# A change to a kernel

A Trainium2 kernel in raw Bass. Each change is traced through the code before it is run; then its result is given, and at the end why.

## The kernel

This version passes the check below.

~~~python
import concourse.bass as bass
from concourse import mybir
from contextlib import ExitStack
P = 128
QUAD = 32
def dlrm_tower_kernel(nc, dense, ids, tables, W1, b1, W2, b2, W3, y):
    fp32, fp32r, fp16, i32 = mybir.dt.float32, mybir.dt.float32r, mybir.dt.float16, mybir.dt.int32
    ALU = mybir.AluOpType
    ACT = mybir.ActivationFunctionType
    B, D = dense.shape
    F = len(tables)
    N = F + 1
    H1, H2 = W2.shape
    TILES = B // P
    PAIRS = TILES // 2
    PAIR_ROWS = N * (N - 1) // 2
    LANES = P // QUAD
    MQ = -(-(N - 1) // LANES)
    UNITS = 4
    UG = P // LANES // UNITS
    BANK = 512
    HC1, HC2 = H1 // P, H2 // P
    LOOKUP = (13, 16, 19, 4, 11)
    GROUPS = ((0, 1, 2, 3), (5, 6, 7, 8), (20, 21, 22, 23), (9, 10, 14, 17), (12, 15, 18), (24, 25, 26))
    NG, GROUP, NL = len(GROUPS), len(GROUPS[0]), len(LOOKUP)
    assert sorted(LOOKUP + sum(GROUPS, ())) == list(range(N)) and GROUPS[0][0] == 0
    ROWS = tables[LOOKUP[0] - 1].shape[0]
    assert all(tables[n - 1].shape[0] == ROWS for n in LOOKUP)
    LC = -(-ROWS // P)
    LP = ROWS // LC
    assert LP * LC == ROWS
    JOBS = [(0, 1), (2,), (3,), (4,)]
    JOB_OF = {x: g for g, job in enumerate(JOBS) for x in job}
    SLOT = {x: job.index(x) for job in JOBS for x in job}
    assert sorted(JOB_OF) == list(range(NL))
    NJ = len(JOBS)
    SHARE = 8
    OHB = 4
    def runs(features):
        out, a = [], 0
        while a < len(features):
            e = a + 1
            step = features[e] - features[a] if e < len(features) else 1
            while e < len(features) and step > 0 and features[e] - features[e - 1] == step:
                e += 1
            out.append((a, features[a], features[e - 1] + 1, step if e > a + 1 else 1, e - a))
            a = e
        return out
    def columns(q):
        return min(MQ, N - 1 - MQ * q)
    def rows_of_chunk(mm):
        return QUAD * sum(mm < columns(q) for q in range(LANES))
    def pair_row(n, m):
        return D + n * (2 * N - n - 1) // 2 + (m - n - 1)
    pair_runs = []
    for n in range(N - 1):
        for q in range(LANES):
            lo = max(0, n - MQ * q)
            if lo < columns(q):
                pair_runs.append((n, lo, columns(q), q))
    def uses_of(jobs):
        first = [("T", 0, k) for k in range(NG)]
        second = [("T", 1, k) for k in range(NG)]
        if not jobs:
            return first + second
        return first + [("J", 0)] + second + [("J", g) for g in range(1, NJ)]
    PRO = [("J", g) for g in range(NJ)]
    STEADY = len(uses_of(True))
    assert len(PRO) % 2 == 0 and STEADY % 2 == 0
    ctx = ExitStack()
    with ctx:
        def sb(name, shape, dt=fp32):
            return ctx.enter_context(nc.sbuf_tensor(name, shape, dt))
        def pb(name, shape):
            return ctx.enter_context(nc.psum_tensor(name, shape, fp32))
        def sem(name):
            return ctx.enter_context(nc.semaphore(name))
        ident = sb("ident", [P, P])
        ident16 = sb("ident16", [P, P], fp16)
        w_dense = sb("w_dense", [D, H1])
        w_dense2 = sb("w_dense2", [D, H1])
        w_pair = sb("w_pair", [P, MQ, H1])
        w2_sb = sb("w2_sb", [P, HC1, H2])
        w3_sb = sb("w3_sb", [P, HC2])
        b1_sb = sb("b1_sb", [P, HC1])
        b2_sb = sb("b2_sb", [P, HC2])
        stage = sb("stage", [LP, 3, LC * D])
        tab_h = sb("tab_h", [LP, NL, LC, D])
        tab_l = sb("tab_l", [LP, NL, LC, D])
        row_i = sb("row_i", [LP, LC], i32)
        row = sb("row", [LP, LC])
        ids_all = sb("ids_all", [P, TILES, F], i32)
        ids16 = sb("ids16", [P, NL, TILES], fp16)
        onehot = sb("onehot", [LP, OHB, LC, 2 * P])
        stash = sb("stash", [D, NL, 2 * P])
        idx = sb("idx", [P, 2, F], i32)
        emb = sb("emb", [P, 2, NG, GROUP, D])
        featT = sb("featT", [D, 2, P, QUAD])
        denseT = sb("denseT", [D, 2, P])
        pairs = sb("pairs", [P, MQ, P])
        h1 = sb("h1", [P, HC1, P])
        h2 = sb("h2", [P, HC2, P])
        y_sb = sb("y_sb", [P, TILES])
        ps_t = pb("ps_t", [P, 2, BANK])
        ps_g = pb("ps_g", [P, 2, UG, P])
        ps_m = pb("ps_m", [P, BANK])
        ps_id = pb("ps_id", [P, 2, 2 * P])
        s_wd, s_wp, s_w2, s_ids = sem("s_wd"), sem("s_wp"), sem("s_w2"), sem("s_ids")
        s_stage = [sem(f"s_stage{x}") for x in range(3)]
        s_gather = [[sem(f"s_gather{b}_{k}") for k in range(NG)] for b in range(2)]
        s_idx = [sem(f"s_idx{b}") for b in range(2)]
        s_dense = [sem(f"s_dense{b}") for b in range(2)]
        s_open = sem("s_open")
        s_out = sem("s_out")
        s_zero, s_zero_feat, s_ident0, s_ident, s_ident16, s_row0, s_row, s_ids16, s_wsum = (
            sem(n) for n in ("s_zero", "s_zero_feat", "s_ident0", "s_ident", "s_ident16", "s_row0", "s_row",
                             "s_ids16", "s_wsum"))
        s_tab_h, s_tab_l = sem("s_tab_h"), sem("s_tab_l")
        s_tr, s_gram, s_p1, s_p2, s_py = (sem(n) for n in ("s_tr", "s_gram", "s_p1", "s_p2", "s_py"))
        s_id, s_looked = sem("s_id"), sem("s_looked")
        s_use_v, s_use_a, s_dt = sem("s_use_v"), sem("s_use_a"), sem("s_dt")
        s_onehot, s_placed = sem("s_onehot"), sem("s_placed")
        s_gram_v, s_gram_a = sem("s_gram_v"), sem("s_gram_a")
        s_h1, s_h2, s_y = sem("s_h1"), sem("s_h2"), sem("s_y")
        block = ctx.enter_context(nc.Block())
        dense_t = dense.rearrange("(p t) d -> t p d", t=TILES)
        ids_t = ids.rearrange("(p t) f -> t p f", t=TILES)
        def unit_move(u, j, q):
            c = columns(q)
            m0 = (N - 1) * j + MQ * q
            s0 = u * UG * LANES + j
            return (pairs[QUAD * q:QUAD * (q + 1), 0:c, s0:s0 + LANES * (UG - 1) + 1:LANES]
                    .rearrange("p m g -> p g m"),
                    ps_g[QUAD * j:QUAD * (j + 1), u % 2, :, m0:m0 + c])
        def group_moves(bank, b, k):
            return [(featT[:, b, :, f0:end:step].rearrange("p s f -> p f s"),
                     ps_t[:, bank, a * P:(a + n) * P].rearrange("p (f s) -> p f s", s=P))
                    for a, f0, end, step, n in runs(GROUPS[k])]
        def stash_moves(b):
            return [(featT[:, b, :, f0:end:step].rearrange("p s f -> p f s"),
                     stash[:, a:a + n, b * P:(b + 1) * P])
                    for a, f0, end, step, n in runs(LOOKUP)]
        def job_move(bank, g):
            n = len(JOBS[g])
            return (stash[:, JOBS[g][0]:JOBS[g][0] + n, :].rearrange("p x s -> p (x s)"),
                    ps_t[:, bank, 0:n * 2 * P])
        def all_pairs(eng, pair):
            pair(0, True, True)
            with eng.Fori(1, PAIRS - 1) as i:
                pair(i, False, True)
            pair(PAIRS - 1, False, False)
        def place(use, i, jobs):
            p = uses_of(jobs).index(use)
            return p % 2, len(PRO) // 2 + STEADY // 2 * i + p // 2
        def transposed(i, b, k):
            return (2 * i + b) * NG + k + 1
        def looked_up(g, r):
            return NL * r + JOBS[g][-1] + 1
        @block.sync
        def _(sp):
            def load_tile(i, b):
                sp.dma_start(idx[:, b, :], ids_t[2 * i + b]).then_inc(s_idx[b], 16)
                sp.dma_start(emb[:, b, 0, 0, :], dense_t[2 * i + b]).then_inc(s_dense[b], 16)
            def load_table(x):
                if x >= 3:
                    sp.wait_ge(s_tab_h, x - 2)
                    sp.wait_ge(s_tab_l, x - 2)
                sp.dma_start(stage[:, x % 3, :],
                             tables[LOOKUP[x] - 1].rearrange("(p c) d -> p (c d)", c=LC)).then_inc(s_stage[x % 3], 16)
            load_tile(0, 0)
            sp.dma_start(ids_all[:], ids.rearrange("(p t) f -> p t f", t=TILES)).then_inc(s_ids, 16)
            load_table(0)
            load_table(1)
            load_tile(0, 1)
            load_table(2)
            sp.dma_start(w_dense[:], W1[0:D, :]).then_inc(s_wd, 16)
            sp.dma_start(w_dense2[:], W1[D + PAIR_ROWS:D + PAIR_ROWS + D, :]).then_inc(s_wd, 16)
            sp.wait_ge(s_zero, 1)
            for z, (n, lo, hi, q) in enumerate(pair_runs):
                if z % SHARE == 0 and 3 + z // SHARE < NL:
                    load_table(3 + z // SHARE)
                r = pair_row(n, 1 + MQ * q + lo)
                part = QUAD * q + n
                sp.dma_start(w_pair[part:part + 1, lo:hi, :],
                             W1[r:r + hi - lo, :].rearrange("(a r) h -> a r h", a=1)).then_inc(s_wp, 16)
            sp.dma_start(w2_sb[:], W2.rearrange("(c p) n -> p c n", p=P)).then_inc(s_w2, 16)
            with nc.allow_non_contiguous_dma(reason="bias and last-layer vectors, 4 bytes a partition"):
                sp.dma_start(b1_sb[:], b1.rearrange("(c p) -> p c", p=P)).then_inc(s_w2, 16)
                sp.dma_start(b2_sb[:], b2.rearrange("(c p) -> p c", p=P)).then_inc(s_w2, 16)
                sp.dma_start(w3_sb[:], W3.rearrange("(c p) o -> p (c o)", p=P)).then_inc(s_w2, 16)
            def pair(i, jobs):
                for b in range(2):
                    sp.wait_ge(s_tr, transposed(i - 1, b, NG - 1))
                    load_tile(i, b)
            with sp.Fori(1, PAIRS) as i:
                pair(i, True)
            sp.wait_ge(s_y, TILES)
            sp.dma_start(y.rearrange("(p t) o -> p (t o)", t=TILES), y_sb[:]).then_inc(s_out, 16)
            sp.wait_ge(s_out, 16)
        @block.gpsimd
        def _(pool):
            pool.memset(ident[:], 0.0).then_inc(s_ident0, 1)
            pool.wait_ge(s_ident0, 1)
            pool.affine_select(out=ident[:], in_=ident[:], compare_op=ALU.not_equal, fill=1.0, base=0,
                               pattern=[[-1, P]], channel_multiplier=1).then_inc(s_ident, 1)
            pool.iota(row_i[:], pattern=[[1, LC]], base=0, channel_multiplier=LC).then_inc(s_row0, 1)
            pool.memset(w_pair[:], 0.0).then_inc(s_zero, 1)
            def tile(i, b):
                pool.wait_ge(s_idx[b], 16 * (i + 1))
                pool.sem_inc(s_open, 1)
                for k in range(NG):
                    for x, n in enumerate(GROUPS[k]):
                        if n:
                            pool.indirect_dma_start(
                                emb[:, b, k, x, :], None, tables[n - 1][:, :],
                                bass.IndirectOffsetOnAxis(ap=idx[:, b, n - 1:n], axis=0),
                            ).then_inc(s_gather[b][k], 16)
            for b in range(2):
                tile(0, b)
            with pool.Fori(1, PAIRS) as i:
                for b in range(2):
                    tile(i, b)
        @block.vector
        def _(dve):
            nc.vector.memset(featT[:, :, :, N:QUAD], 0.0).then_inc(s_zero_feat, 1)
            dve.wait_ge(s_row0, 1)
            nc.vector.tensor_copy(row[:], row_i[:]).then_inc(s_row, 1)
            dve.wait_ge(s_ident, 1)
            nc.vector.tensor_copy(ident16[:], ident[:]).then_inc(s_ident16, 1)
            dve.wait_ge(s_ids, 16)
            for x, n in enumerate(LOOKUP):
                nc.vector.tensor_copy(ids16[:, x, :], ids_all[:, :, n - 1]).then_inc(s_ids16, 1)
            dve.wait_ge(s_row, 1)
            def one_hots(x, r):
                dve.wait_ge(s_id, NJ * r + JOB_OF[x] + 1)
                before = NL * r + x - OHB + 1 if x >= OHB else NL * (r - 1) + (x + OHB if x + OHB < NL else x) + 1
                if x >= OHB or not (isinstance(r, int) and r == 0):
                    dve.wait_ge(s_looked, before)
                for c in range(LC):
                    last = nc.vector.tensor_scalar(onehot[:, x % OHB, c, :].bitcast(fp32r), ps_id[0:LP, SLOT[x], :],
                                                   row[:, c:c + 1], None, ALU.is_equal)
                last.then_inc(s_onehot, 1)
            def evacuate(use, i, jobs):
                bank, _ = place(use, i, jobs)
                if bank:
                    return
                if use[0] == "J":
                    dve.wait_ge(s_looked, looked_up(use[1], i + 1))
                    dve.wait_ge(s_placed, 2 * (i + 1))
                    nc.vector.tensor_copy(*job_move(0, use[1])).then_inc(s_use_v, 1)
                    return
                _, b, k = use
                dve.wait_ge(s_tr, transposed(i, b, k))
                if k == 0:
                    nc.vector.tensor_copy(denseT[:, b, :], ps_t[:, 0, 0:P]).then_inc(s_dt, 1)
                for move in group_moves(0, b, k):
                    last = nc.vector.tensor_copy(*move)
                last.then_inc(s_use_v, 1)
            def gram(i, b, units):
                t = 2 * i + b
                for u in units:
                    dve.wait_ge(s_gram, t * UNITS + u + 1)
                    for j in (0, 1):
                        for q in range(LANES):
                            last = nc.vector.tensor_copy(*unit_move(u, j, q))
                    last.then_inc(s_gram_v, 1)
            for g in range(NJ):
                for x in JOBS[g]:
                    one_hots(x, 0)
                for x in JOBS[g]:
                    dve.wait_ge(s_stage[x % 3], 16 * (x // 3 + 1))
                    dve.wait_ge(s_tab_h, x + 1)
                    nc.vector.tensor_tensor(tab_l[:, x].rearrange("p c d -> p (c d)").bitcast(fp32r), stage[:, x % 3, :],
                                            tab_h[:, x].rearrange("p c d -> p (c d)"), ALU.subtract).then_inc(s_tab_l, 1)
                if g % 2:
                    dve.wait_ge(s_looked, looked_up(g - 1, 0))
                    nc.vector.tensor_copy(*job_move(0, g - 1)).then_inc(s_use_v, 1)
            dve.wait_ge(s_wd, 32)
            nc.vector.tensor_tensor(w_dense[:], w_dense[:], w_dense2[:], ALU.add).then_inc(s_wsum, 1)
            def evacuate_tile(i, b, jobs, g):
                for k in range(NG):
                    evacuate(("T", b, k), i, jobs)
                    if jobs and k % 2 == 0 and k // 2 < len(JOBS[g]):
                        one_hots(JOBS[g][k // 2], i + 1)
            def pair(i, first, jobs):
                evacuate_tile(i, 0, jobs, 0)
                if jobs:
                    one_hots(JOBS[1][0], i + 1)
                    evacuate(("J", 0), i, jobs)
                    for x in JOBS[1][1:]:
                        one_hots(x, i + 1)
                gram(i, 0, range(UNITS))
                evacuate_tile(i, 1, jobs, 2)
                if jobs:
                    evacuate(("J", 1), i, jobs)
                    for x in JOBS[3]:
                        one_hots(x, i + 1)
                gram(i, 1, (0, 1))
                if jobs:
                    evacuate(("J", 2), i, jobs)
                gram(i, 1, (2, 3))
                if jobs:
                    evacuate(("J", 3), i, jobs)
            all_pairs(dve, pair)
        @block.scalar
        def _(act):
            for x in range(NL):
                act.wait_ge(s_stage[x % 3], 16 * (x // 3 + 1))
                nc.scalar.copy(tab_h[:, x].rearrange("p c d -> p (c d)").bitcast(fp32r),
                               stage[:, x % 3, :]).then_inc(s_tab_h, 1)
                if x == JOBS[2][-1]:
                    act.wait_ge(s_looked, looked_up(1, 0))
                    nc.scalar.copy(*job_move(1, 1)).then_inc(s_use_a, 1)
            act.wait_ge(s_looked, looked_up(3, 0))
            nc.scalar.copy(*job_move(1, 3)).then_inc(s_use_a, 1)
            def evacuate(use, i, jobs):
                bank, _ = place(use, i, jobs)
                if not bank:
                    return
                if use[0] == "J":
                    act.wait_ge(s_looked, looked_up(use[1], i + 1))
                    act.wait_ge(s_placed, 2 * (i + 1))
                    nc.scalar.copy(*job_move(1, use[1])).then_inc(s_use_a, 1)
                    return
                _, b, k = use
                act.wait_ge(s_tr, transposed(i, b, k))
                if k == 0:
                    nc.scalar.copy(denseT[:, b, :], ps_t[:, 1, 0:P]).then_inc(s_dt, 1)
                for move in group_moves(1, b, k):
                    last = nc.scalar.copy(*move)
                last.then_inc(s_use_a, 1)
            def gram(i, b, units):
                t = 2 * i + b
                for u in units:
                    act.wait_ge(s_gram, t * UNITS + u + 1)
                    for j in (2, 3):
                        for q in range(LANES):
                            last = nc.scalar.copy(*unit_move(u, j, q))
                    last.then_inc(s_gram_a, 1)
            def relu1(t):
                act.wait_ge(s_p1, t + 1)
                for c in range(HC1):
                    last = nc.scalar.activation(h1[:, c, :], ps_m[:, c * P:(c + 1) * P], ACT.Relu,
                                                bias=b1_sb[:, c:c + 1])
                last.then_inc(s_h1, 1)
            def relu2(t):
                act.wait_ge(s_p2, t + 1)
                for c in range(HC2):
                    last = nc.scalar.activation(h2[:, c, :], ps_m[:, c * P:(c + 1) * P], ACT.Relu,
                                                bias=b2_sb[:, c:c + 1])
                last.then_inc(s_h2, 1)
            def take_y(t):
                act.wait_ge(s_py, t + 1)
                nc.scalar.copy(y_sb[:, bass.ds(t, 1)], ps_m[:, HC2 * P:HC2 * P + 1]).then_inc(s_y, 1)
            def pair(i, first, jobs):
                act.wait_ge(s_use_v, len(PRO) // 2 + STEADY // 2 * i)
                act.wait_ge(s_use_a, len(PRO) // 2 + STEADY // 2 * i)
                if not first:
                    act.wait_ge(s_gram, 2 * i * UNITS)
                evacuate(("T", 0, 0), i, jobs)
                evacuate(("T", 0, 1), i, jobs)
                for b in range(2):
                    for move in stash_moves(b):
                        last = nc.scalar.copy(*move)
                    last.then_inc(s_placed, 1)
                for k in range(2, NG):
                    evacuate(("T", 0, k), i, jobs)
                if not first:
                    relu1(2 * i - 1)
                    relu2(2 * i - 1)
                if jobs:
                    evacuate(("J", 0), i, jobs)
                if not first:
                    take_y(2 * i - 1)
                gram(i, 0, range(UNITS))
                for k in range(NG):
                    evacuate(("T", 1, k), i, jobs)
                if first:
                    act.wait_ge(s_w2, 64)
                relu1(2 * i)
                relu2(2 * i)
                if jobs:
                    evacuate(("J", 1), i, jobs)
                take_y(2 * i)
                gram(i, 1, (0, 1))
                if jobs:
                    evacuate(("J", 2), i, jobs)
                gram(i, 1, (2, 3))
                if jobs:
                    evacuate(("J", 3), i, jobs)
            all_pairs(act, pair)
            relu1(TILES - 1)
            relu2(TILES - 1)
            take_y(TILES - 1)
        @block.tensor
        def _(pe):
            pe.wait_ge(s_ident16, 1)
            pe.wait_ge(s_ids16, NL)
            def spread_ids(g, r):
                if g >= 1 or not (isinstance(r, int) and r == 0):
                    pe.wait_ge(s_onehot, NL * r + JOBS[g][0])
                for x in JOBS[g]:
                    for b in range(2):
                        last = nc.tensor.matmul(ps_id[:, SLOT[x], b * P:(b + 1) * P],
                                                ids16[:, x, bass.ds(2 * r + b, 1)].to_broadcast([P, P]),
                                                ident16[:], start=True, stop=True)
                last.then_inc(s_id, 1)
            def lookup(g, r, bank, freed, some=(0, 1)):
                if some[0] == 0 and not (isinstance(freed, int) and freed == 0):
                    pe.wait_ge(s_use_a if bank else s_use_v, freed)
                for x in JOBS[g][some[0]:some[-1] + 1]:
                    if isinstance(r, int) and r == 0:
                        pe.wait_ge(s_tab_h, x + 1)
                        pe.wait_ge(s_tab_l, x + 1)
                    pe.wait_ge(s_onehot, NL * r + x + 1)
                    out = ps_t[:, bank, SLOT[x] * 2 * P:(SLOT[x] + 1) * 2 * P]
                    for c in range(LC):
                        for part in (tab_h, tab_l):
                            last = nc.tensor.matmul(out, part[:, x, c, :].bitcast(fp32r),
                                                    onehot[:, x % OHB, c, :].bitcast(fp32r),
                                                    start=(c == 0 and part is tab_h),
                                                    stop=(c == LC - 1 and part is tab_l))
                    last.then_inc(s_looked, 1)
            def job(g, i, some=(0, 1)):
                bank, freed = place(("J", g), i, True)
                lookup(g, i + 1, bank, freed, some)
            def transposes(i, b, jobs, groups):
                for k in groups:
                    bank, freed = place(("T", b, k), i, jobs)
                    pe.wait_ge(s_use_a if bank else s_use_v, freed)
                    if k == 0:
                        pe.wait_ge(s_dense[b], 16 * (i + 1))
                    pe.wait_ge(s_gather[b][k], 16 * (len(GROUPS[k]) - (k == 0)) * (i + 1))
                    for x in range(len(GROUPS[k])):
                        last = nc.tensor.transpose(ps_t[:, bank, x * P:(x + 1) * P], emb[:, b, k, x, :], ident[:])
                    last.then_inc(s_tr, 1)
            def gram(i, b, units, jobs):
                t = 2 * i + b
                if units[0] == 0:
                    for k in (NG - 2, NG - 1):
                        bank, freed = place(("T", b, k), i, jobs)
                        pe.wait_ge(s_use_a if bank else s_use_v, freed + 1)
                    pe.wait_ge(s_placed, t + 1)
                    if isinstance(t, int) and t == 0:
                        pe.wait_ge(s_zero_feat, 1)
                for u in units:
                    if not isinstance(t, int) or t * UNITS + u >= 2:
                        pe.wait_ge(s_gram_v, t * UNITS + u - 1)
                        pe.wait_ge(s_gram_a, t * UNITS + u - 1)
                    for g in range(UG):
                        s0 = (u * UG + g) * LANES
                        last = nc.tensor.matmul(ps_g[:, u % 2, g, 0:LANES * (N - 1)],
                                                featT[:, b, s0:s0 + LANES, :],
                                                featT[:, b, s0:s0 + LANES, 1:N], start=True, stop=True)
                    last.then_inc(s_gram, 1)
            def layer1_ready(t):
                if isinstance(t, int) and t == 0:
                    pe.wait_ge(s_wsum, 1)
                    pe.wait_ge(s_wp, 16 * len(pair_runs))
                    pe.wait_ge(s_w2, 64)
                else:
                    pe.wait_ge(s_y, t)
                pe.wait_ge(s_dt, t + 1)
                pe.wait_ge(s_gram_v, (t + 1) * UNITS)
                pe.wait_ge(s_gram_a, (t + 1) * UNITS)
            def layer1(b, c):
                cols = slice(c * P, (c + 1) * P)
                nc.tensor.matmul(ps_m[:, cols], w_dense[:, cols], denseT[:, b, :], start=True, stop=False)
                for mm in range(MQ):
                    rows = rows_of_chunk(mm)
                    last = nc.tensor.matmul(ps_m[:, cols], w_pair[0:rows, mm, cols], pairs[0:rows, mm, :],
                                            start=False, stop=(mm == MQ - 1))
                if c == HC1 - 1:
                    last.then_inc(s_p1, 1)
            def layer1_and_transposes(t, i, b, jobs):
                transposes(i, b, jobs, (0, 1))
                layer1_ready(t)
                for c in range(HC1):
                    layer1(1 - b, c)
                    if c + 2 < NG:
                        transposes(i, b, jobs, (c + 2,))
            def layer2(t):
                pe.wait_ge(s_h1, t + 1)
                for c2 in range(HC2):
                    for c in range(HC1):
                        last = nc.tensor.matmul(ps_m[:, c2 * P:(c2 + 1) * P], w2_sb[:, c, c2 * P:(c2 + 1) * P],
                                                h1[:, c, :], start=(c == 0), stop=(c == HC1 - 1))
                last.then_inc(s_p2, 1)
            def layer3(t):
                pe.wait_ge(s_h2, t + 1)
                for c2 in range(HC2):
                    last = nc.tensor.matmul(ps_m[:, HC2 * P:HC2 * P + 1], h2[:, c2, :], w3_sb[:, c2:c2 + 1],
                                            start=(c2 == 0), stop=(c2 == HC2 - 1))
                last.then_inc(s_py, 1)
            spread_ids(0, 0)
            for g in range(NJ):
                if g + 1 < NJ:
                    spread_ids(g + 1, 0)
                lookup(g, 0, g % 2, g // 2)
            def pair(i, first, jobs):
                if jobs:
                    spread_ids(0, i + 1)
                if first:
                    transposes(i, 0, jobs, range(NG))
                else:
                    layer1_and_transposes(2 * i - 1, i, 0, jobs)
                if jobs:
                    job(0, i, (0,))
                    spread_ids(1, i + 1)
                if not first:
                    layer2(2 * i - 1)
                if jobs:
                    job(0, i, (1,))
                if not first:
                    layer3(2 * i - 1)
                gram(i, 0, range(UNITS), jobs)
                if jobs:
                    spread_ids(2, i + 1)
                layer1_and_transposes(2 * i, i, 1, jobs)
                if jobs:
                    job(1, i, (0,))
                    spread_ids(3, i + 1)
                layer2(2 * i)
                if jobs:
                    job(1, i, (1,))
                layer3(2 * i)
                gram(i, 1, (0, 1), jobs)
                if jobs:
                    job(2, i)
                gram(i, 1, (2, 3), jobs)
                if jobs:
                    job(3, i)
            all_pairs(pe, pair)
            layer1_ready(TILES - 1)
            for c in range(HC1):
                layer1(1, c)
            layer2(TILES - 1)
            layer3(TILES - 1)
_F = 26
_INS = (['r_dense_features', 'ids'] + [f'tbl_{f}' for f in range(_F)]
        + ['W_top1', 'b_top1', 'W_top2', 'b_top2', 'W_top3'])
def kernel(**inputs):
    import numpy as _np
    import concourse.bacc as _bacc
    from concourse import mybir as _mybir
    from concourse.bass_utils import run_bass_kernel_spmd as _run
    nc = _bacc.Bacc("TRN2", target_bir_lowering=False, num_devices=1)
    arrays, args = {}, []
    for name in _INS:
        a = _np.ascontiguousarray(inputs[name])
        arrays[f"in_{name}_dram"] = a
        args.append(nc.dram_tensor(f"in_{name}_dram", a.shape, _mybir.dt.from_np(a.dtype), kind="ExternalInput").ap())
    batch = inputs['r_dense_features'].shape[0]
    out = nc.dram_tensor("out_0_dram", (batch, 1), _mybir.dt.float32, kind="ExternalOutput").ap()
    dlrm_tower_kernel(nc, args[0], args[1], args[2:2 + _F], *args[2 + _F:], out)
    r = _run(nc, [arrays], core_ids=[0])
    return r.results[0]["out_0_dram"]
~~~

## The check

Each version is built for the chip and then run in the instruction-level simulator with its race detector on. The run must end, and the outputs must be finite and agree with the reference within bounds. A version can fail by a data race, a semaphore race, a deadlock, NaN or inf, wrong values, a read of memory that it has not written, or a refusal by the build. The simulator fills memory that was never written with NaN and refuses most reads of bytes that still belong to an earlier tile.

## Change 1, to the kernel above

~~~diff
--- before.py
+++ after.py
@@ -16,6 +16,7 @@
     PAIR_ROWS = N * (N - 1) // 2
     LANES = P // QUAD
     MQ = -(-(N - 1) // LANES)
+    Z = MQ + 1
     UNITS = 4
     UG = P // LANES // UNITS
     BANK = 512
@@ -48,8 +49,6 @@
         return out
     def columns(q):
         return min(MQ, N - 1 - MQ * q)
-    def rows_of_chunk(mm):
-        return QUAD * sum(mm < columns(q) for q in range(LANES))
     def pair_row(n, m):
         return D + n * (2 * N - n - 1) // 2 + (m - n - 1)
     pair_runs = []
@@ -79,12 +78,14 @@
         ident16 = sb("ident16", [P, P], fp16)
         w_dense = sb("w_dense", [D, H1])
         w_dense2 = sb("w_dense2", [D, H1])
-        w_pair = sb("w_pair", [P, MQ, H1])
+        w1_h = sb("w1_h", [P, Z, H1])
+        w1_l = sb("w1_l", [P, Z, H1])
         w2_sb = sb("w2_sb", [P, HC1, H2])
         w3_sb = sb("w3_sb", [P, HC2])
         b1_sb = sb("b1_sb", [P, HC1])
         b2_sb = sb("b2_sb", [P, HC2])
-        stage = sb("stage", [LP, 3, LC * D])
+        early = sb("early", [P, 3 * LC * D])
+        stage = early[0:LP, :].rearrange("p (x c) -> p x c", x=3)
         tab_h = sb("tab_h", [LP, NL, LC, D])
         tab_l = sb("tab_l", [LP, NL, LC, D])
         row_i = sb("row_i", [LP, LC], i32)
@@ -96,10 +97,12 @@
         idx = sb("idx", [P, 2, F], i32)
         emb = sb("emb", [P, 2, NG, GROUP, D])
         featT = sb("featT", [D, 2, P, QUAD])
-        denseT = sb("denseT", [D, 2, P])
-        pairs = sb("pairs", [P, MQ, P])
-        h1 = sb("h1", [P, HC1, P])
-        h2 = sb("h2", [P, HC2, P])
+        z_raw = early[:, 0:Z * 2 * P].rearrange("p (z s) -> p z s", z=Z)
+        z_h = sb("z_h", [P, Z, 2 * P])
+        z_l = sb("z_l", [P, Z, 2 * P])
+        h1 = early[:, Z * 2 * P:(Z + HC1) * 2 * P].rearrange("p (c s) -> p c s", c=HC1)
+        h2 = sb("h2", [P, HC2, 2 * P])
+        w_pair = featT[:, 1].rearrange("p s f -> p (s f)")[:, 0:MQ * H1].rearrange("p (m h) -> p m h", m=MQ)
         y_sb = sb("y_sb", [P, TILES])
         ps_t = pb("ps_t", [P, 2, BANK])
         ps_g = pb("ps_g", [P, 2, UG, P])
@@ -115,21 +118,23 @@
         s_zero, s_zero_feat, s_ident0, s_ident, s_ident16, s_row0, s_row, s_ids16, s_wsum = (
             sem(n) for n in ("s_zero", "s_zero_feat", "s_ident0", "s_ident", "s_ident16", "s_row0", "s_row",
                              "s_ids16", "s_wsum"))
+        s_w1_h, s_w1_l, s_zero_z = sem("s_w1_h"), sem("s_w1_l"), sem("s_zero_z")
         s_tab_h, s_tab_l = sem("s_tab_h"), sem("s_tab_l")
         s_tr, s_gram, s_p1, s_p2, s_py = (sem(n) for n in ("s_tr", "s_gram", "s_p1", "s_p2", "s_py"))
         s_id, s_looked = sem("s_id"), sem("s_looked")
         s_use_v, s_use_a, s_dt = sem("s_use_v"), sem("s_use_a"), sem("s_dt")
         s_onehot, s_placed = sem("s_onehot"), sem("s_placed")
         s_gram_v, s_gram_a = sem("s_gram_v"), sem("s_gram_a")
+        s_z_h, s_z_l = sem("s_z_h"), sem("s_z_l")
         s_h1, s_h2, s_y = sem("s_h1"), sem("s_h2"), sem("s_y")
         block = ctx.enter_context(nc.Block())
         dense_t = dense.rearrange("(p t) d -> t p d", t=TILES)
         ids_t = ids.rearrange("(p t) f -> t p f", t=TILES)
-        def unit_move(u, j, q):
+        def unit_move(b, u, j, q):
             c = columns(q)
             m0 = (N - 1) * j + MQ * q
-            s0 = u * UG * LANES + j
-            return (pairs[QUAD * q:QUAD * (q + 1), 0:c, s0:s0 + LANES * (UG - 1) + 1:LANES]
+            s0 = b * P + u * UG * LANES + j
+            return (z_raw[QUAD * q:QUAD * (q + 1), 0:c, s0:s0 + LANES * (UG - 1) + 1:LANES]
                     .rearrange("p m g -> p g m"),
                     ps_g[QUAD * j:QUAD * (j + 1), u % 2, :, m0:m0 + c])
         def group_moves(bank, b, k):
@@ -194,7 +199,7 @@
                     load_tile(i, b)
             with sp.Fori(1, PAIRS) as i:
                 pair(i, True)
-            sp.wait_ge(s_y, TILES)
+            sp.wait_ge(s_y, PAIRS)
             sp.dma_start(y.rearrange("(p t) o -> p (t o)", t=TILES), y_sb[:]).then_inc(s_out, 16)
             sp.wait_ge(s_out, 16)
         @block.gpsimd
@@ -222,7 +227,7 @@
                     tile(i, b)
         @block.vector
         def _(dve):
-            nc.vector.memset(featT[:, :, :, N:QUAD], 0.0).then_inc(s_zero_feat, 1)
+            nc.vector.memset(featT[:, 0, :, N:QUAD], 0.0).then_inc(s_zero_feat, 1)
             dve.wait_ge(s_row0, 1)
             nc.vector.tensor_copy(row[:], row_i[:]).then_inc(s_row, 1)
             dve.wait_ge(s_ident, 1)
@@ -252,7 +257,7 @@
                 _, b, k = use
                 dve.wait_ge(s_tr, transposed(i, b, k))
                 if k == 0:
-                    nc.vector.tensor_copy(denseT[:, b, :], ps_t[:, 0, 0:P]).then_inc(s_dt, 1)
+                    nc.vector.tensor_copy(z_raw[:, MQ, b * P:(b + 1) * P], ps_t[:, 0, 0:P]).then_inc(s_dt, 1)
                 for move in group_moves(0, b, k):
                     last = nc.vector.tensor_copy(*move)
                 last.then_inc(s_use_v, 1)
@@ -262,8 +267,13 @@
                     dve.wait_ge(s_gram, t * UNITS + u + 1)
                     for j in (0, 1):
                         for q in range(LANES):
-                            last = nc.vector.tensor_copy(*unit_move(u, j, q))
+                            last = nc.vector.tensor_copy(*unit_move(b, u, j, q))
                     last.then_inc(s_gram_v, 1)
+            def split(i, b):
+                cols = slice(b * P, (b + 1) * P)
+                dve.wait_ge(s_z_h, 2 * i + b + 1)
+                nc.vector.tensor_tensor(z_l[:, :, cols].bitcast(fp32r), z_raw[:, :, cols], z_h[:, :, cols],
+                                        ALU.subtract).then_inc(s_z_l, 1)
             for g in range(NJ):
                 for x in JOBS[g]:
                     one_hots(x, 0)
@@ -275,6 +285,10 @@
                 if g % 2:
                     dve.wait_ge(s_looked, looked_up(g - 1, 0))
                     nc.vector.tensor_copy(*job_move(0, g - 1)).then_inc(s_use_v, 1)
+            for mm in range(MQ):
+                for q in range(LANES):
+                    if mm == columns(q):
+                        nc.vector.memset(z_raw[QUAD * q:QUAD * (q + 1), mm:MQ, :], 0.0).then_inc(s_zero_z, 1)
             dve.wait_ge(s_wd, 32)
             nc.vector.tensor_tensor(w_dense[:], w_dense[:], w_dense2[:], ALU.add).then_inc(s_wsum, 1)
             def evacuate_tile(i, b, jobs, g):
@@ -284,6 +298,12 @@
                         one_hots(JOBS[g][k // 2], i + 1)
             def pair(i, first, jobs):
                 evacuate_tile(i, 0, jobs, 0)
+                if first:
+                    dve.wait_ge(s_w1_h, 2)
+                    nc.vector.tensor_tensor(w1_l[:, MQ, :].bitcast(fp32r), w_dense[:], w1_h[:, MQ, :], ALU.subtract)
+                    nc.vector.tensor_tensor(w1_l[:, 0:MQ, :].bitcast(fp32r), w_pair, w1_h[:, 0:MQ, :],
+                                            ALU.subtract).then_inc(s_w1_l, 1)
+                    nc.vector.memset(featT[:, 1, :, N:QUAD], 0.0).then_inc(s_zero_feat, 1)
                 if jobs:
                     one_hots(JOBS[1][0], i + 1)
                     evacuate(("J", 0), i, jobs)
@@ -295,10 +315,12 @@
                     evacuate(("J", 1), i, jobs)
                     for x in JOBS[3]:
                         one_hots(x, i + 1)
+                split(i, 0)
                 gram(i, 1, (0, 1))
                 if jobs:
                     evacuate(("J", 2), i, jobs)
                 gram(i, 1, (2, 3))
+                split(i, 1)
                 if jobs:
                     evacuate(("J", 3), i, jobs)
             all_pairs(dve, pair)
@@ -325,7 +347,7 @@
                 _, b, k = use
                 act.wait_ge(s_tr, transposed(i, b, k))
                 if k == 0:
-                    nc.scalar.copy(denseT[:, b, :], ps_t[:, 1, 0:P]).then_inc(s_dt, 1)
+                    nc.scalar.copy(z_raw[:, MQ, b * P:(b + 1) * P], ps_t[:, 1, 0:P]).then_inc(s_dt, 1)
                 for move in group_moves(1, b, k):
                     last = nc.scalar.copy(*move)
                 last.then_inc(s_use_a, 1)
@@ -335,23 +357,35 @@
                     act.wait_ge(s_gram, t * UNITS + u + 1)
                     for j in (2, 3):
                         for q in range(LANES):
-                            last = nc.scalar.copy(*unit_move(u, j, q))
+                            last = nc.scalar.copy(*unit_move(b, u, j, q))
                     last.then_inc(s_gram_a, 1)
-            def relu1(t):
-                act.wait_ge(s_p1, t + 1)
-                for c in range(HC1):
-                    last = nc.scalar.activation(h1[:, c, :], ps_m[:, c * P:(c + 1) * P], ACT.Relu,
-                                                bias=b1_sb[:, c:c + 1])
+            def move_stash(b):
+                for move in stash_moves(b):
+                    last = nc.scalar.copy(*move)
+                last.then_inc(s_placed, 1)
+            def split(i, b):
+                t = 2 * i + b
+                cols = slice(b * P, (b + 1) * P)
+                act.wait_ge(s_dt, t + 1)
+                act.wait_ge(s_gram_v, (t + 1) * UNITS)
+                act.wait_ge(s_gram_a, (t + 1) * UNITS)
+                nc.scalar.copy(z_h[:, :, cols].bitcast(fp32r), z_raw[:, :, cols]).then_inc(s_z_h, 1)
+            def relu1(i, half):
+                act.wait_ge(s_p1, 2 * i + half + 1)
+                for c in range(HC1 // 2):
+                    c1 = HC1 // 2 * half + c
+                    last = nc.scalar.activation(h1[:, c1, :], ps_m[:, c * 2 * P:(c + 1) * 2 * P], ACT.Relu,
+                                                bias=b1_sb[:, c1:c1 + 1])
                 last.then_inc(s_h1, 1)
-            def relu2(t):
-                act.wait_ge(s_p2, t + 1)
+            def relu2(i):
+                act.wait_ge(s_p2, i + 1)
                 for c in range(HC2):
-                    last = nc.scalar.activation(h2[:, c, :], ps_m[:, c * P:(c + 1) * P], ACT.Relu,
+                    last = nc.scalar.activation(h2[:, c, :], ps_m[:, c * 2 * P:(c + 1) * 2 * P], ACT.Relu,
                                                 bias=b2_sb[:, c:c + 1])
                 last.then_inc(s_h2, 1)
-            def take_y(t):
-                act.wait_ge(s_py, t + 1)
-                nc.scalar.copy(y_sb[:, bass.ds(t, 1)], ps_m[:, HC2 * P:HC2 * P + 1]).then_inc(s_y, 1)
+            def take_y(i):
+                act.wait_ge(s_py, i + 1)
+                nc.scalar.copy(y_sb[:, bass.ds(2 * i, 2)], ps_m[:, 0:2]).then_inc(s_y, 1)
             def pair(i, first, jobs):
                 act.wait_ge(s_use_v, len(PRO) // 2 + STEADY // 2 * i)
                 act.wait_ge(s_use_a, len(PRO) // 2 + STEADY // 2 * i)
@@ -359,39 +393,47 @@
                     act.wait_ge(s_gram, 2 * i * UNITS)
                 evacuate(("T", 0, 0), i, jobs)
                 evacuate(("T", 0, 1), i, jobs)
-                for b in range(2):
-                    for move in stash_moves(b):
-                        last = nc.scalar.copy(*move)
-                    last.then_inc(s_placed, 1)
-                for k in range(2, NG):
+                move_stash(0)
+                if not first:
+                    move_stash(1)
+                for k in range(2, NG - 1):
                     evacuate(("T", 0, k), i, jobs)
                 if not first:
-                    relu1(2 * i - 1)
-                    relu2(2 * i - 1)
-                if jobs:
-                    evacuate(("J", 0), i, jobs)
-                if not first:
-                    take_y(2 * i - 1)
+                    relu1(i - 1, 0)
+                evacuate(("T", 0, NG - 1), i, jobs)
+                if first:
+                    act.wait_ge(s_wsum, 1)
+                    nc.scalar.copy(w1_h[:, MQ, :].bitcast(fp32r), w_dense[:]).then_inc(s_w1_h, 1)
+                    act.wait_ge(s_wp, 16 * len(pair_runs))
+                    nc.scalar.copy(w1_h[:, 0:MQ, :].bitcast(fp32r), w_pair).then_inc(s_w1_h, 1)
+                    act.wait_ge(s_w1_l, 1)
+                    move_stash(1)
+                else:
+                    relu1(i - 1, 1)
                 gram(i, 0, range(UNITS))
-                for k in range(NG):
+                split(i, 0)
+                for k in range(NG - 2):
                     evacuate(("T", 1, k), i, jobs)
+                if not first:
+                    relu2(i - 1)
+                for k in (NG - 2, NG - 1):
+                    evacuate(("T", 1, k), i, jobs)
+                if jobs:
+                    evacuate(("J", 1), i, jobs)
                 if first:
                     act.wait_ge(s_w2, 64)
-                relu1(2 * i)
-                relu2(2 * i)
-                if jobs:
-                    evacuate(("J", 1), i, jobs)
-                take_y(2 * i)
+                else:
+                    take_y(i - 1)
                 gram(i, 1, (0, 1))
-                if jobs:
-                    evacuate(("J", 2), i, jobs)
                 gram(i, 1, (2, 3))
+                split(i, 1)
                 if jobs:
                     evacuate(("J", 3), i, jobs)
             all_pairs(act, pair)
-            relu1(TILES - 1)
-            relu2(TILES - 1)
-            take_y(TILES - 1)
+            for half in range(2):
+                relu1(PAIRS - 1, half)
+            relu2(PAIRS - 1)
+            take_y(PAIRS - 1)
         @block.tensor
         def _(pe):
             pe.wait_ge(s_ident16, 1)
@@ -441,8 +483,8 @@
                         bank, freed = place(("T", b, k), i, jobs)
                         pe.wait_ge(s_use_a if bank else s_use_v, freed + 1)
                     pe.wait_ge(s_placed, t + 1)
-                    if isinstance(t, int) and t == 0:
-                        pe.wait_ge(s_zero_feat, 1)
+                    if isinstance(t, int) and t < 2:
+                        pe.wait_ge(s_zero_feat, t + 1)
                 for u in units:
                     if not isinstance(t, int) or t * UNITS + u >= 2:
                         pe.wait_ge(s_gram_v, t * UNITS + u - 1)
@@ -453,44 +495,36 @@
                                                 featT[:, b, s0:s0 + LANES, :],
                                                 featT[:, b, s0:s0 + LANES, 1:N], start=True, stop=True)
                     last.then_inc(s_gram, 1)
-            def layer1_ready(t):
-                if isinstance(t, int) and t == 0:
-                    pe.wait_ge(s_wsum, 1)
-                    pe.wait_ge(s_wp, 16 * len(pair_runs))
-                    pe.wait_ge(s_w2, 64)
-                else:
-                    pe.wait_ge(s_y, t)
-                pe.wait_ge(s_dt, t + 1)
-                pe.wait_ge(s_gram_v, (t + 1) * UNITS)
-                pe.wait_ge(s_gram_a, (t + 1) * UNITS)
-            def layer1(b, c):
+            def layer1(i, c):
+                half, slot = divmod(c, HC1 // 2)
+                if slot == 0:
+                    if half:
+                        pe.wait_ge(s_h1, 2 * i + 1)
+                    elif not isinstance(i, int) or i:
+                        pe.wait_ge(s_y, i)
+                    pe.wait_ge(s_z_h, 2 * i + 2)
+                    pe.wait_ge(s_z_l, 2 * i + 2)
                 cols = slice(c * P, (c + 1) * P)
-                nc.tensor.matmul(ps_m[:, cols], w_dense[:, cols], denseT[:, b, :], start=True, stop=False)
-                for mm in range(MQ):
-                    rows = rows_of_chunk(mm)
-                    last = nc.tensor.matmul(ps_m[:, cols], w_pair[0:rows, mm, cols], pairs[0:rows, mm, :],
-                                            start=False, stop=(mm == MQ - 1))
-                if c == HC1 - 1:
+                products = [(w, z, zz) for zz in range(Z) for w, z in ((w1_h, z_h), (w1_h, z_l), (w1_l, z_h))]
+                for k, (w, z, zz) in enumerate(products):
+                    last = nc.tensor.matmul(ps_m[:, slot * 2 * P:(slot + 1) * 2 * P], w[:, zz, cols].bitcast(fp32r),
+                                            z[:, zz, :].bitcast(fp32r), start=(k == 0), stop=(k == len(products) - 1))
+                if slot == HC1 // 2 - 1:
                     last.then_inc(s_p1, 1)
-            def layer1_and_transposes(t, i, b, jobs):
-                transposes(i, b, jobs, (0, 1))
-                layer1_ready(t)
+            def layer2(i, c2):
+                if c2 == 0:
+                    pe.wait_ge(s_h1, 2 * i + 2)
                 for c in range(HC1):
-                    layer1(1 - b, c)
-                    if c + 2 < NG:
-                        transposes(i, b, jobs, (c + 2,))
-            def layer2(t):
-                pe.wait_ge(s_h1, t + 1)
-                for c2 in range(HC2):
-                    for c in range(HC1):
-                        last = nc.tensor.matmul(ps_m[:, c2 * P:(c2 + 1) * P], w2_sb[:, c, c2 * P:(c2 + 1) * P],
-                                                h1[:, c, :], start=(c == 0), stop=(c == HC1 - 1))
-                last.then_inc(s_p2, 1)
-            def layer3(t):
-                pe.wait_ge(s_h2, t + 1)
-                for c2 in range(HC2):
-                    last = nc.tensor.matmul(ps_m[:, HC2 * P:HC2 * P + 1], h2[:, c2, :], w3_sb[:, c2:c2 + 1],
-                                            start=(c2 == 0), stop=(c2 == HC2 - 1))
+                    last = nc.tensor.matmul(ps_m[:, c2 * 2 * P:(c2 + 1) * 2 * P], w2_sb[:, c, c2 * P:(c2 + 1) * P],
+                                            h1[:, c, :], start=(c == 0), stop=(c == HC1 - 1))
+                if c2 == HC2 - 1:
+                    last.then_inc(s_p2, 1)
+            def layer3(i):
+                pe.wait_ge(s_h2, i + 1)
+                for b in range(2):
+                    for c2 in range(HC2):
+                        last = nc.tensor.matmul(ps_m[:, b:b + 1], h2[:, c2, b * P:(b + 1) * P], w3_sb[:, c2:c2 + 1],
+                                                start=(c2 == 0), stop=(c2 == HC2 - 1))
                 last.then_inc(s_py, 1)
             spread_ids(0, 0)
             for g in range(NJ):
@@ -500,42 +534,53 @@
             def pair(i, first, jobs):
                 if jobs:
                     spread_ids(0, i + 1)
-                if first:
-                    transposes(i, 0, jobs, range(NG))
-                else:
-                    layer1_and_transposes(2 * i - 1, i, 0, jobs)
+                transposes(i, 0, jobs, (0, 1))
+                if not first:
+                    layer1(i - 1, 0)
+                transposes(i, 0, jobs, (2, 3))
+                if not first:
+                    layer1(i - 1, 1)
+                transposes(i, 0, jobs, range(4, NG))
                 if jobs:
                     job(0, i, (0,))
+                if not first:
+                    layer1(i - 1, 2)
+                if jobs:
                     spread_ids(1, i + 1)
-                if not first:
-                    layer2(2 * i - 1)
-                if jobs:
                     job(0, i, (1,))
                 if not first:
-                    layer3(2 * i - 1)
+                    layer1(i - 1, 3)
                 gram(i, 0, range(UNITS), jobs)
                 if jobs:
                     spread_ids(2, i + 1)
-                layer1_and_transposes(2 * i, i, 1, jobs)
-                if jobs:
-                    job(1, i, (0,))
+                transposes(i, 1, jobs, (0, 1))
+                if not first:
+                    layer2(i - 1, 0)
+                transposes(i, 1, jobs, (2, 3))
+                if not first:
+                    layer2(i - 1, 1)
+                transposes(i, 1, jobs, range(4, NG))
+                if jobs:
+                    job(1, i)
                     spread_ids(3, i + 1)
-                layer2(2 * i)
-                if jobs:
-                    job(1, i, (1,))
-                layer3(2 * i)
+                if not first:
+                    layer3(i - 1)
                 gram(i, 1, (0, 1), jobs)
                 if jobs:
                     job(2, i)
                 gram(i, 1, (2, 3), jobs)
                 if jobs:
                     job(3, i)
+                if first:
+                    pe.wait_ge(s_w1_h, 2)
+                    pe.wait_ge(s_w1_l, 1)
+                    pe.wait_ge(s_w2, 64)
             all_pairs(pe, pair)
-            layer1_ready(TILES - 1)
             for c in range(HC1):
-                layer1(1, c)
-            layer2(TILES - 1)
-            layer3(TILES - 1)
+                layer1(PAIRS - 1, c)
+            for c2 in range(HC2):
+                layer2(PAIRS - 1, c2)
+            layer3(PAIRS - 1)
 _F = 26
 _INS = (['r_dense_features', 'ids'] + [f'tbl_{f}' for f in range(_F)]
         + ['W_top1', 'b_top1', 'W_top2', 'b_top2', 'W_top3'])
~~~

### Trace

1. Hunks in order.
- `Z = MQ + 1`: N = 27, MQ = 7, Z = 8; `rows_of_chunk` removed.
- SBUF: `w1_h`, `w1_l` [P, 8, H1], `z_h`, `z_l` new; `stage`, `z_raw`, `h1` become views of `early`; `w_pair` becomes a view of `featT[:, 1]`; `h2` doubles.
- New semaphores `s_w1_h`, `s_w1_l`, `s_zero_z`, `s_z_h`, `s_z_l`.
- `unit_move` takes `b` and writes `z_raw`.
- Sync waits `s_y` at PAIRS.
- Vector: the `featT` memset is split by half; the dense block goes to `z_raw[:, 7]`; `split`; a `z_raw` memset; `w1_l` and the second `featT` memset in the first pair.
- Scalar: `move_stash`, `split`, `relu1` per half, `take_y` per pair, `w1_h` copies; evacuations of J0 and J2 removed.
- Tensor: `s_zero_feat` waits; layers 1 to 3 per pair on `ps_m`; new order.

2. Shapes. D = 128 follows from `ps_t[:, bank, a * P:...]` being copied to `featT` on D partitions. H1, H2 and ROWS are not printed. `ps_m` has 512 columns; the old layer 1 needs HC1 ≤ 4, and the new calls `layer1(i - 1, 0..3)` fit HC1 = 4. The `w_pair` view needs 7·512 = 3584 ≤ 128·32 = 4096. `z_raw` plus `h1` need 12·256 = 3072 columns of `early`, which holds 3·LC·128; this fits only for LC ≥ 8, and LC is not printed. The SBUF total cannot be formed without it; growth is w1 32 KiB plus z 16 KiB, less about 20 KiB removed.

3. Removed Scalar evacuations. `uses_of(True)`: T0 at positions 0–5, J0 at 6, T1 at 7–12, J1 13, J2 14, J3 15. J0 and J2 are even, bank 0, so Scalar's `evacuate` returned at `if not bank` before any wait. No wait or increment is lost.

4. `z_raw` over `stage`. `z_raw` covers columns 0–2047 of `early`. columns(3) = min(7, 26 − 21) = 5, so the memset runs once: partitions 96–127, chunks 5–6, columns 1280–1791. With LC = 8 these lie in stage slot 1 (1024–2047). Its last readers are table x = 4 (4 % 3 = 1): Scalar's `tab_h` copy, ordered by `dve.wait_ge(s_tab_h, x + 1)` with x = 4, and Vector's own `tensor_tensor(tab_l[:, 4] ...)`. After that subtract comes `dve.wait_ge(s_looked, looked_up(2, 0))` = 4, which covers `s_tab_l` ≥ 4 only (x = 3), not 5. So Vector's read of slot 1 and the memset are linked only by queue order with one copy between. Both are on one in-order engine, and it is a write after a read. It is an unguarded candidate; overlap depends on LP and LC.

5. `s_zero_z` is incremented and never waited on. Reader: Scalar's `split(0, 0)`, behind `s_gram_v` ≥ 4, incremented by later Vector instructions; those completions come many instructions after the memset. `s_wsum`, incremented by the next Vector op, is also awaited by Scalar. Ordered through later increments of the same engine, not by its own semaphore.

6. First dense write `z_raw[:, 7, 0:128]` (columns 1792–1919) by Vector behind `s_tr` ≥ 1; that transpose follows PE's lookup of x = 4, which waited `s_tab_h` and `s_tab_l` ≥ 5. Stage is dead by then.

7. `w_pair` over `featT[:, 1]`. Pool memsets it, Sync fills it behind `s_zero`, Scalar reads it behind `s_wp`. Vector then runs, after `dve.wait_ge(s_w1_h, 2)`:
`tensor_tensor(w1_l[:, 0:MQ, :], w_pair, w1_h[:, 0:MQ, :], ...)` then immediately `memset(featT[:, 1, :, N:QUAD], 0.0)`. The memset writes columns 27–31 of every 32, inside the 3584 columns the subtract has just read. There is no `dve.wait_ge(s_w1_l, 1)` between them. The Trainium skill, "VectorE: DVE Perf Modes", says the per-op drain is a start-to-start gap and not a visibility fence, and measures stale data for read-after-write; for write-after-read it does not say. This pair has no semaphore edge: second candidate. Other writers of `featT[:, 1]`: Scalar's `move_stash(1)` and T1 moves follow `act.wait_ge(s_w1_l, 1)`; Vector's T1 moves follow a transpose into bank 0, after PE's gram waited `s_placed` ≥ 1 only, again queue order on Vector.

8. Deadlock in pair 0? Scalar waits `s_w1_l` after giving `s_w1_h` = 2; Vector's `evacuate_tile(0, 0)` needs transposes k = 0, 2, 4 and `s_id` for job 0; PE's k = 5 waits `s_use_a` for k = 3, given earlier. Vector's J0 evacuation waits `s_placed` ≥ 2, given after `s_w1_l`. No cycle.

9. Steady `z_raw` reuse, pair i = 1. Vector writes `z_raw[:, 7, 0:128]` at T(0,0); Scalar's `split(0, 0)` was awaited by Vector's `s_z_h` ≥ 1. Tile 1's dense block: position 7, bank 1, Scalar. It overwrites columns read by Vector's `split(i − 1, 1)`; Scalar's pair start waits `s_use_v` ≥ 2 + 8i, whose last increment in pair i − 1 is J2 (position 14), before Vector's `split(i − 1, 1)`. But Scalar has run `relu1(i − 1, 0)`, behind layer 1, behind `s_z_l` ≥ 2i. Ordered. Gram moves for tile 0 follow PE's gram, after the same wait.

10. `z_h`, `z_l` overwrite. Scalar `split(i, 0)` follows `relu1(i − 1, 1)`, `s_p1` ≥ 2i, all layer 1 done. Vector's `split` follows `s_z_h`. Both safe.

11. `ps_m`. Half 1 waits `s_h1` ≥ 2i + 1; layer 2 waits 2i + 2; layer 3 waits `s_h2`; next layer 1 waits `s_y` ≥ i. Slot 1's `start=True` clears bits after slot 0's group has finished. `h1` rewrite by `relu1(i, 0)` follows layer 1 of i, after layer 2 of i − 1 in PE order; matmuls complete in order. Final `s_y` = PAIRS.

12. Deadlock in steady state? PE `layer1(i − 1, 2)` needs `relu1(i − 1, 0)`, which follows T(0,3) on Scalar: available. PE gram(i, 0) needs T(0,5), before `relu1(i − 1, 1)`. Job(1) at position 13 needs T(1,4) on Scalar, after `relu2`, after `layer2(i − 1, 1)`, issued earlier. `gram(i, 1)` on Scalar follows `take_y`, layer 3 precedes. PE job(2) needs `one_hots(3)` done in `evacuate_tile(i, 1)`. `layer1(i − 1, 0)` needs `s_z_l` = 2i from pair i − 1's end. Nothing blocks.

13. Values. Three products drop only low·low. `w_pair` partitions with n ≥ 26 and chunks 5–6 of lane 3 are zero; the matching `z_raw` rows are finite (zeroed `featT` columns, step 4's memset). `take_y` writes tiles 2i, 2i + 1 from columns 0, 1.

14. Weighing. All cross-engine edges close. Two Vector write-after-read pairs have no semaphore: the `z_raw` memset over stage slot 1 and the `featT[:, 1]` memset directly behind the `w1_l` subtract. Vector's queue is strict FIFO per the Trainium skill, "PSUM — Partial Sum Buffer", and a streaming read issued earlier precedes the later write, so these are possible reports rather than certain ones. The riskiest access is the `featT[:, 1]` memset over `w_pair`; against Scalar it is closed by `dve.wait_ge(s_w1_h, 2)`, against Vector only by queue order, back to back. The forecast leans to the race detector flagging that pair.

Verdict before the run: it fails with a data race (chance of passing: 42 in 100).

### Result

The version failed with a data race.

~~~text
RaceCondition: Single-core race (core 0)
WRITE(early) without proper synchronization with prior op READ(early) which is DVE instruction #54, but this WRITE is only synchronized with DVE instructions through #45.
Prior Instruction I-547 : DVE TensorTensor wait:S[s_tab_h]>=5 out=[dt.float32r@tab_l_set+4096:[[5120, 125], [1, 1024]]] in=[dt.float32@early_set+1024:[[3072, 125], [1, 1024]], dt.float32@tab_h_set+4096:[[5120, 125], [1, 1024]]] op=AluOpType.subtract  update:S[s_tab_l]++1
Current Instruction I-550 : DVE Memset out=[dt.float32@early_set+296192:[[3072, 32], [1, 512]]] mode=Const constant=0  update:S[s_zero_z]++1
~~~

## Trying a fix

Step 4 already found this fault. Prior I-547, DVE #54, is its `tab_l[:, 4]` subtract reading `early` from column 1024; current I-550 is the `z_raw` memset, whose offset 296192 is partition 96, column 1280. Coverage ends at #45, so `s_tab_l` must reach 5. Step 7's back-to-back pair on `featT[:, 1]` has the same slip.

~~~diff
--- before.py
+++ after.py
@@ -286,4 +286,5 @@
                     dve.wait_ge(s_looked, looked_up(g - 1, 0))
                     nc.vector.tensor_copy(*job_move(0, g - 1)).then_inc(s_use_v, 1)
+            dve.wait_ge(s_tab_l, NL)
             for mm in range(MQ):
                 for q in range(LANES):
@@ -304,4 +305,5 @@
                     nc.vector.tensor_tensor(w1_l[:, 0:MQ, :].bitcast(fp32r), w_pair, w1_h[:, 0:MQ, :],
                                             ALU.subtract).then_inc(s_w1_l, 1)
+                    dve.wait_ge(s_w1_l, 1)
                     nc.vector.memset(featT[:, 1, :, N:QUAD], 0.0).then_inc(s_zero_feat, 1)
                 if jobs:
~~~

`s_tab_l` reaches NL only when all five subtracts have completed, and `s_w1_l` reaches 1 only after the `w_pair` read. Both increments come from earlier Vector instructions, so neither wait can deadlock, and no space is added. Later reuse of `z_raw`, `h1` and `z_h` is ordered through Tensor waits. What remains is a fault hidden behind this early stop, in the steady loop or in the fp32r products, so a pass is likely but not certain. Chance of passing: 82 in 100.

The patched version passed the check.

The run confirms that waiting for the fifth `s_tab_l` increment ends the reported race, and that the simulated program then completes with values within bounds. It does not show that the wait on `s_w1_l` was needed, since both waits were tried together. The patched version was not run on a chip. The patch cures the fault and keeps the whole change; it adds only two waits on Vector.

## Why change 1 failed

The deciding rule comes from the message: a write by a Vector instruction must be synchronised with an earlier Vector instruction's read of the same bytes even on that one engine, and queue order on Vector does not count. Before the change, only `load_table` overwrote `stage`, behind `sp.wait_ge(s_tab_l, x - 2)`, so no Vector write could follow those reads unguarded.

Harm on a chip is unsettled: the Trainium skill, "VectorE: DVE Perf Modes", measures stale data for same-engine read-after-write, and here a write follows a read with one copy between.

The trace in hindsight. The final lean named the wrong pair. Step 4 found the reported one, with correct columns and semaphore value; it rested on an assumed LC = 8, which the message's slot of 1024 columns confirms.

Step 14, "leans to the race detector flagging that pair": the `z_raw` memset precedes the first pair on Vector and is met first. "possible reports rather than certain ones": no wait before that memset covers the subtract for x = 4, so under the message's rule the report follows from the code.

Step 7, "again queue order on Vector": PE's `gram` waits `s_gram_a` ≥ 1 at u = 2, which Scalar gives after `act.wait_ge(s_w1_l, 1)`, so Vector's T1 moves are ordered. In the same step, "inside the 3584 columns" is too wide: the memset covers all 128 groups of 32 columns, and only the first 112 groups lie in the `w_pair` view.

Step 2, "growth is w1 32 KiB plus z 16 KiB": the sum leaves out the doubled `h2`, which adds HC2 · 512 bytes a partition.

The failing run settles that the checker rejects an unguarded same-engine write-after-read. Whether it would also report the `featT[:, 1]` memset was not tested: the failing run stopped earlier, and the patched version has a wait there.

To carry over. When a raw Bass change makes one buffer a view of another, find the last reader of the old contents and check that the first new write waits, directly or through another engine's wait, for a semaphore count that is reached only once that reader has completed, even when both are compute instructions on one engine, where an explicit drain between them serves too. For a compute reader, the count may be the reader's own or that of a later compute instruction on its engine. Rank such unguarded pairs by program order.
